# A change to a kernel

A Trainium2 kernel in raw Bass. Each change is traced through the code before it is run; then its result is given, and at the end why.

## The inputs

From the reference program:

~~~python
kernel_name = 'mk_prb_d1_jaxref_r8_2f543c'
~~~

The reference program's inputs, by name, type and shape:

~~~text
L0_attn_hidden_states: float32 [4, 512, 256]
L0_attn_Wq: float32 [256, 4096]
L0_attn_Wk: float32 [256, 512]
L0_attn_Wv: float32 [256, 512]
L0_attn_Wo: float32 [4096, 256]
L0_attn_q_norm_w: float32 [128]
L0_attn_k_norm_w: float32 [128]
L0_ffn_w_gating: float32 [2, 256, 1024]
L0_ffn_w_linear: float32 [1024, 256]
~~~

## The kernel

This version passes the check below. Parts that the changes do not touch are left out, as marked.

~~~python
from contextlib import ExitStack
import concourse.bass as bass
from concourse import mybir
F32 = mybir.dt.float32
F32R = mybir.dt.float32r
BF16 = mybir.dt.bfloat16
U16 = mybir.dt.uint16
U32 = mybir.dt.uint32
FP8 = mybir.dt.float8e4
ALU = mybir.AluOpType
ACT = mybir.ActivationFunctionType
P = 128
# ... lines 13 to 19 left out
def build(nc, x, wq, wk, wv, wo, q_w, k_w, w_gating, w_linear, cos_t, sin_t, ident, mask, out):
    B, S, C = x.shape
    D = q_w.shape[0]
    H = wq.shape[1] // D
    KV = wk.shape[1] // D
    G = H // KV
    CC = C // P
    NB = S // P
    F = w_gating.shape[2]
    FC = F // P
    NGROUP = B * KV
    NH = B * H
    NQ = H // 4
# ... lines 33 to 44 stand in the diff
        for kind, i, s in (("L", 0, 0), ("L", 1, 1), ("K", 0, 4), ("K", 1, 6), ("T", 0, 7), ("K", 2, 8), ("T", 1, 9),
                           ("K", 3, 10), ("T", 2, 11), ("V", 0, 12), ("T", 3, 13), ("V", 1, 14), ("V", 2, 15),
                           ("V", 3, 16)):
            at_step[s0 + s] = (kind, b, i)
    gate_step = [21, 54, 87, 107]
    for b in range(B):
        for i in range(2 * FC):
            at_step[gate_step[b] + i] = ("G", b, i)
        for i in range(2):
            at_step[gate_step[b] + 2 * FC + 2 + i] = ("D", b, i)
    slots = prologue + [at_step[t] for t in sorted(at_step)]
    order = {s: i for i, s in enumerate(slots)}
# ... lines 57 to 62 stand in the diff
    def units_with_low(u):
        return u - (u + 3) // 4
    def stage_dmas(s):
        kind, b, i = s
# ... lines 67 to 72 stand in the diff
    def gate_at(t):
        s = at_step.get(t)
        return (s[1], s[2] // 2) if s and s[0] == "G" and s[2] % 2 == 0 else None
    with ExitStack() as ctx:
        def sb(name, shape, dt=F32):
            return ctx.enter_context(nc.sbuf_tensor(name, shape, dt))
        def sem(name):
            return ctx.enter_context(nc.semaphore(name))
# ... lines 81 to 86 left out
        wkv_split = dram("wkv_split", [2, P, 2, CC, W4])
# ... lines 88 to 91 left out
        y_sb = sb("y_sb", [P, YR, NB, C])
        xnT_hi = sb("xnT_hi", [P, 2, CC, S], F32R)
        xnT_lo = sb("xnT_lo", [P, 2, CC, S], F32R)
        xnT8 = sb("xnT8", [P, 2, CC, S], FP8)
        xn = sb("xn", [P, 2, C])
        wq_sb = sb("wq_sb", [P, 2, 2, CC, W4], F32R)
# ... lines 98 to 101 left out
        q_hi = sb("q_hi", [P, 2, 4, 3 * P], F32R)
        q_lo = sb("q_lo", [P, 2, 4, 3 * P], F32R)
        rope_a = sb("rope_a", [P, W4])
        rope_b = sb("rope_b", [P, W4])
        k_square = sb("k_square", [P, 4, D], BF16)
        cq = sb("cq", [P, NB, D])
        sq = sb("sq", [P, NB, D])
        ck = sb("ck", [P, NB, D])
        sk = sb("sk", [P, NB, D])
# ... lines 111 to 124 left out
        idf = sb("idf", [P, P])
        maskf = sb("maskf", [P, S])
        bn = sb("bn", [P, NB, 6])
        mv = sb("mv", [P, NB, 2])
# ... lines 129 to 135 left out
        k_sumsq = sb("k_sumsq", [P, 4])
        k_rstd = sb("k_rstd", [P, 4])
# ... lines 138 to 160 left out
        wv0_hi = oT_hi[:].rearrange("p a (c n) -> p (a c) n", n=W4)
        wv0_lo = oT_lo[:].rearrange("p a (c n) -> p (a c) n", n=W4)
# ... lines 163 to 168 stand in the diff
        def psum(name):
            return ctx.enter_context(nc.psum_tensor(name, [P, 512], F32))
        bank_s = [psum("bank_s0"), psum("bank_s1")]
        bank_t = [psum("bank_t0"), psum("bank_t1")]
# ... lines 173 to 182 stand in the diff
        wk_hi_done, wk_lo_done, wv_hi_done, wv_lo_done = sem("wk_hi_done"), sem("wk_lo_done"), sem("wv_hi_done"), sem("wv_lo_done")
        wq_in, wq_out, wo_in, wo_out = sems("wq_in", 2), sems("wq_out", 2), sems("wo_in", WOR), sems("wo_out", WOR)
        wq_hi_done, wq_lo_done, wo_hi_done, wo_lo_done = sem("wq_hi_done"), sem("wq_lo_done"), sem("wo_hi_done"), sem("wo_lo_done")
        wf_in, wf_chain, wf_sum, wf_done = sems("wf_in", 2), sem("wf_chain"), sem("wf_sum"), sem("wf_done")
        kt_in, v_in = sems("kt_in", 2), sem("v_in")
        stage0_out, stage_out = sems("stage0_out", 4), sem("stage_out")
        tables_made = sem("tables_made")
        ln_chain, ln_rs, xn_ready = sem("ln_chain"), sem("ln_rs"), sem("xn_ready")
# ... lines 191 to 197 stand in the diff
        ffn_added, y_added, y_out = sem("ffn_added"), sem("y_added"), sem("y_out")
        q_ready, q_rope, q_sq, q_ms, q_pow = sem("q_ready"), sem("q_rope"), sem("q_sq"), sem("q_ms"), sem("q_pow")
        q_added, qT_ready, q_hi_done, q_lo_done = sem("q_added"), sem("qT_ready"), sem("q_hi_done"), sem("q_lo_done")
# ... lines 201 to 214 left out
        def heads_of(t):
            return t[:].rearrange("p (h d) -> p h d", d=D)
# ... lines 217 to 222 left out
        def _(sp):
# ... lines 224 to 235 left out
            def store_wq(q):
                sp.wait_ge(wq_hi_done, CC * (q + 1))
                sp.wait_ge(wq_lo_done, CC * (q + 1))
                sp.dma_start(wq_split[q].rearrange("p a c n -> p (a c n)"),
                             wq_sb[:, q % 2].rearrange("p a c n -> p (a c n)").bitcast(F32)).then_inc(wq_out[q % 2], 16)
# ... lines 241 to 259 left out
            def load_x(b):
                if b >= YR:
                    sp.wait_ge(y_out, 16 * (b - YR + 1))
                sp.dma_start(y_sb[:, b % YR], x_rows[b]).then_inc(x_in[b % YR], 16)
# ... lines 264 to 267 left out
            def load_wf(i):
                if i >= 2:
                    sp.wait_ge(wf_done, i - 1)
                if i < 8:
                    src, dst = wg_rows[:, i // 4, i // 2 % 2, (i % 2) * 512:(i % 2 + 1) * 512], w_stage[:, i % 2]
                else:
                    src, dst = wl_rows[:, (i - 8) * 2:(i - 8) * 2 + 2], w_stage[:, i % 2].rearrange("p (k n) -> p k n", k=2)
                sp.dma_start(dst, src).then_inc(wf_in[i % 2], 16)
            def load_kt(g):
                b = g // KV
                if g >= 2:
                    for i in range(NB):
# ... lines 280 to 286 stand in the diff
                             kt_split[g].rearrange("p a s -> p (a s)")).then_inc(kt_in[g % 2], 16)
                sp.dma_start(kt0_ring[:, g % 2], kt_first[g]).then_inc(kt_in[g % 2], 16)
            def load_v(g):
                b = g // KV
                if g >= 1:
                    sp.wait_ge(out_ready, G * g)
                if g == 0:
                    for i in range(4):
                        sp.wait_ge(stage0_out[i], 16 * stage0_total[i])
                elif g % KV == 0:
                    sp.wait_ge(stage_out, stores_before(("V", b, NB - 1)) + 16)
                sp.dma_start(v_cur[:].rearrange("p a j d -> p (a j d)").bitcast(F32),
                             v_split[g].rearrange("p a j d -> p (a j d)")).then_inc(v_in, 16)
# ... lines 300 to 306 stand in the diff
                    hi, lo = stage0_hi[:, r * W4:(r + 1) * W4], stage0_lo[:, r * W4:(r + 1) * W4]
                    f = kt0_stage if kind == "T" else v3_stage
                    done = stage0_out[r]
# ... lines 310 to 329 left out
            for j in range(NB):
                sp.dma_start(y_sb[:, 0, j], x_rows[0, :, j]).then_inc(x0_in[j], 16)
            sp.dma_start(wk_raw[:], wk_rows).then_inc(wk_in, 16)
            sp.dma_start(idf[:], ident).then_inc(ident_in, 16)
# ... lines 334 to 368 stand in the diff
                if 0 <= t - 2 < H:
# ... lines 370 to 379 stand in the diff
                    load_v(t // G)
# ... lines 381 to 386 stand in the diff
                        if b == 1:
                            sp.wait_ge(wkv_out, 16 * 4)
                        sp.dma_start(wkv[:].rearrange("p a c n -> p (a c n)").bitcast(F32),
                                     wkv_split[0].rearrange("p a c n -> p (a c n)")).then_inc(wkv_in, 16)
# ... lines 391 to 404 left out
        def _(pe):
            def three_pass(bank_ap, a_hi, a_lo, b_hi, b_lo, first, last):
                pe.matmul(bank_ap, a_hi, b_hi, start=first, stop=False)
                pe.matmul(bank_ap, a_hi, b_lo, start=False, stop=False)
                return pe.matmul(bank_ap, a_lo, b_hi, start=False, stop=last)
            def slot(s, outs):
# ... lines 411 to 433 stand in the diff
                        pe.wait_ge(wk_lo_done, CC)
                    elif b == 0:
                        pe.wait_ge(wv_hi_done, CC)
                        pe.wait_ge(wv_lo_done, CC)
                    else:
                        pe.wait_ge(wkv_in, 16 * (2 * b - (1 if kind == "K" else 0)))
                    w_hi, w_lo = (wv0_hi, wv0_lo) if b == 0 and kind == "V" else (wkv[:, 0], wkv[:, 1])
                    t = slice(i * P, (i + 1) * P)
                    for c in range(CC):
# ... lines 443 to 449 stand in the diff
                    if b == 0 and i == 0:
                        pe.wait_ge(wf_done, NWF)
                    for c in range(CC):
                        mm = pe.matmul(bank[:], wg8[:, i % 2 * CC + c, i // 2 * P:(i // 2 + 1) * P], xnT8[:, b % 2, c],
# ... lines 454 to 461 left out
            def q_proj(u):
# ... lines 463 to 465 left out
                if q < NQ:
                    pe.wait_ge(wq_hi_done, CC * (q + 1))
                    pe.wait_ge(wq_lo_done, CC * (q + 1))
                elif c == 0:
# ... lines 470 to 483 stand in the diff
                if not 0 <= u < NUNIT:
                    return
# ... lines 486 to 492 stand in the diff
                    return
                q, g, h = n // 4, n // G, n % 4
                bank = bank_s[i % 2]
# ... lines 496 to 502 left out
                    pe.wait_ge(min_done[i - 2], n + 1)
# ... lines 504 to 511 stand in the diff
                    w = (i + 1) * P
                    rows = slice((i - 1) * P, i * P)
                    mm = three_pass(bank[:, 0:w], q_hi[:, q % 2, h, rows], q_lo[:, q % 2, h, rows],
# ... lines 515 to 528 left out
            def weighted_values(n, t):
# ... lines 530 to 534 left out
                if n % G == 0:
# ... lines 536 to 542 stand in the diff
                               pT_lo[:, r, 4 * j * P:(3 * j + 4) * P], j == 0, False)
                mm = pe.matmul(bank_o[:, S - P:S], v3_cur[:], pT_last[:, r], start=False, stop=True)
                mm.then_inc(out_ready, 1)
            def out_proj(n):
# ... lines 547 to 564 left out
                mm.then_inc(wo_done, 1)
            def extra(t):
                if t in at_step:
                    slot(at_step[t], min(max(t - LAG + 1, 0), NH))
# ... lines 569 to 590 stand in the diff
            def body(t):
                q_proj(t + 4)
# ... lines 593 to 607 left out
        def _(dve):
# ... lines 609 to 621 left out
            def ln_variance(b):
                dve.wait_ge(ln_chain, 3 * b + 2)
# ... lines 624 to 637 stand in the diff
                    i = dve.tensor_scalar(norm_w[:, a], norm_w[:, a], -float(D) ** 0.5, None, ALU.mult)
# ... lines 639 to 648 stand in the diff
                to, fro = slice((part - 1) * 64, part * 64), slice((2 - part) * 64, (3 - part) * 64)
                return dve.tensor_tensor(heads_of(dst_b)[:, :, to], src[:, :, fro],
                                         s_tab[:, to].unsqueeze(1).broadcast_to([P, 4, 64]), ALU.mult)
            def q_rotate(u):
                if not 0 <= u < NUNIT:
                    return
                if u == 0:
                    dve.wait_ge(tables_made, 3)
                dve.wait_ge(q_ready, u + 1)
                if u > 0:
# ... lines 659 to 672 stand in the diff
                    return
# ... lines 674 to 677 left out
            def k_mean_square(b, c):
                m = NB * b + c
                dve.wait_ge(k_sq, m + 1)
# ... lines 681 to 697 stand in the diff
                    return
# ... lines 699 to 706 stand in the diff
                    dve.wait_ge(pT_ready[i], n - 1)
                dve.tensor_tensor_reduce(probs[:, r, tri(i)], bank_s[i % 2][:, 0:w], maskf[:, S - w:S],
                                         scale=q_scale[:, q % 2, i, n % 4:n % 4 + 1], scalar=NO_MIN, op0=ALU.add, op1=ALU.min,
                                         accum_out=exp_bias[:, r, i:i + 1]).then_inc(min_done[i], 1)
# ... lines 711 to 736 left out
            def slot_low(s):
                if s is None:
                    return
# ... lines 740 to 746 stand in the diff
                    dve.tensor_tensor(y, y, ffn_b[:, i], ALU.add).then_inc(ffn_added, 1)
# ... lines 748 to 754 stand in the diff
                    dve.tensor_tensor(xnT_lo[:, b % 2, :, t], bank[:].rearrange("p (c t) -> p c t", c=CC),
                                      xnT_hi[:, b % 2, :, t].bitcast(F32), ALU.subtract).then_inc(slot_lo, 1)
# ... lines 757 to 760 left out
            def wf_exponent(i):
                dve.wait_ge(wf_in[i % 2], 16 * (i // 2 + 1))
                dve.tensor_scalar(w_pow[:, i % 2].bitcast(U32), w_stage[:, i % 2].bitcast(U32), 0x7F800000, None,
                                  ALU.bitwise_and).then_inc(wf_chain, 1)
            def wf_magic(i):
                dve.wait_ge(wf_chain, 2 * i + 1)
                dve.tensor_scalar(w_pow[:, i % 2], w_pow[:, i % 2], E4M3_MIN_NORMAL, 1.5 * 2.0 ** 20, ALU.max,
                                  ALU.mult).then_inc(wf_chain, 1)
            def wf_round(i):
                dve.wait_ge(wf_sum, i + 1)
                dve.tensor_tensor(wf_target(i), w_stage[:, i % 2], w_pow[:, i % 2], ALU.subtract).then_inc(wf_done, 1)
            def act_first(b, hc, part):
                n = FC * b + hc
                if part == 0:
# ... lines 775 to 777 left out
                    if hc == 0 and b < B - 1:
                        dve.wait_ge(stage_out, stores_before(("V", b + 1, NB - 1)) + 16)
# ... lines 780 to 786 stand in the diff
                    dve.tensor_scalar(act_magic[:].bitcast(U16), act_b[:].bitcast(U16), 0x7F80, None, ALU.bitwise_and).then_inc(act_exp, 1)
            def act_second(b, hc, part):
# ... lines 789 to 800 left out
            def extra(t, part):
                for b in range(1, B):
# ... lines 803 to 814 left out
                    if t == H * b + LAG and part == 0:
                        add_batch(b - 1)
# ... lines 817 to 834 stand in the diff
# ... lines 835 to 842 left out
# ... lines 843 to 875 stand in the diff
# ... lines 876 to 896 left out
        def _(act):
            def p_blocks(t, r, i, w):
                return t[:, r].rearrange("p (k t) -> p k t", t=P)[:, i:i + 3 * (w - 1) + 1:3]
            def slot_high(s):
# ... lines 901 to 905 left out
                if kind == "L":
# ... lines 907 to 909 left out
                    src = bank[:].rearrange("p (c t) -> p c t", c=CC)
# ... lines 911 to 919 stand in the diff
                        p = staged.index(s)
# ... lines 921 to 948 left out
                else:
                    if b > 0:
                        act.wait_ge(ffn_added, 2 * b - 1 + i)
                    act.activation(ffn_b[:, i], bank[:], ACT.Copy).then_inc(slot_hi, 1)
            def heads_of_row(t):
# ... lines 954 to 965 stand in the diff
                    return
                act.wait_ge(q_rope, u + 1)
# ... lines 968 to 974 stand in the diff
                if not 0 <= u < NUNIT:
                    return
                act.wait_ge(qT_ready, u + 1)
                q, c = u // 4, u % 4
# ... lines 979 to 985 stand in the diff
# ... lines 986 to 1012 left out
            def wq_high(q, c):
                act.wait_ge(wq_in[q % 2], 16 * (q // 2 + 1))
                if q >= 2:
                    act.wait_ge(wq_out[q % 2], 16 * (q // 2))
                act.activation(wq_sb[:, q % 2, 0, c], wq_raw[:, c], ACT.Copy).then_inc(wq_hi_done, 1)
# ... lines 1018 to 1022 left out
            def weights_high(t):
# ... lines 1024 to 1026 left out
                if q < NQ and t % 4 in (1, 2):
# ... lines 1028 to 1034 stand in the diff
            def gate_tanh(b, hc):
                n = FC * b + hc
                act.wait_ge(g_arg, n + 1)
                act.activation(gate_t[:, n % 2], gate_t[:, n % 2], ACT.Tanh).then_inc(g_tanh, 1)
            def late(t):
                s = k_slot_after(t, 0)
                if s:
                    k_squares(s[1], s[2])
                g = gate_at(t)
                if g:
                    gate_square(*g)
                g = gate_at(t - 1)
                if g:
                    gate_tanh(*g)
# ... lines 1049 to 1084 stand in the diff
            def body(t):
                q_squares(t + 4)
# ... lines 1087 to 1102 left out
        def _(pool):
            def low_part(lo, raw, hi, done):
                pool.tensor_tensor(lo, raw, hi.bitcast(F32), ALU.subtract).then_inc(done, 1)
# ... lines 1106 to 1114 left out
            def q_power(u):
                if not 0 <= u < NUNIT:
                    return
                q, c = u // 4, u % 4
                pool.wait_ge(q_ms, u + 1)
                if q >= 2:
                    pool.wait_ge(min_done[c], 4 * (q - 1))
                pool.tensor_tensor(q_scale[:, q % 2, c], q_meansq[:, u % 2], neg_half[:], ALU.pow).then_inc(q_pow, 1)
            def k_power(b, c):
# ... lines 1124 to 1130 stand in the diff
                    return
                pool.wait_ge(q_rope, u + 1)
                pool.tensor_tensor(rope_a[:], rope_a[:], rope_b[:], ALU.add).then_inc(q_added, 1)
            def k_add(b, c):
                m = NB * b + c
                pool.wait_ge(k_rope, m + 1)
# ... lines 1137 to 1151 stand in the diff
                pool.wait_ge(inv_done, n + 1)
                p = probs[:, n % 2, tri(i)]
                pool.tensor_scalar(p, p, inv_sum[:, n % 2, i:i + 1], 1.0, ALU.mult, ALU.mult).then_inc(probs_ready[i], 1)
            def wf_add(i):
                pool.wait_ge(wf_chain, 2 * i + 2)
                pool.tensor_tensor(w_stage[:, i % 2], w_stage[:, i % 2], w_pow[:, i % 2], ALU.add).then_inc(wf_sum, 1)
            def gate_argument(b, hc):
                n = FC * b + hc
                t = gate_t[:, n % 2]
                pool.wait_ge(g_sq, n + 1)
# ... lines 1162 to 1173 stand in the diff
                g = gate_at(t - 1)
                if g:
                    gate_argument(*g)
                if 0 <= t - 2 < H:
                    wo_low(t - 2)
                q = t // 4 + 2
                if q < NQ and t % 4 in (2, 3):
# ... lines 1181 to 1212 stand in the diff
            wq_low(1, 1)
            def body(t):
# ... lines 1215 to 1217 left out
                normalise(t, 0)
# ... lines 1219 to 1226 stand in the diff
def kernel(L0_attn_hidden_states, L0_attn_Wq, L0_attn_Wk, L0_attn_Wv, L0_attn_Wo, L0_attn_q_norm_w,
# ... lines 1228 to 1231 left out
    S, D = L0_attn_hidden_states.shape[1], L0_attn_q_norm_w.shape[0]
# ... lines 1233 to 1235 left out
    sin_t = np.concatenate([-np.sin(angle), np.sin(angle)], axis=1).astype(np.float32)
    cos_t = cos_t.reshape(S // P, P, D).transpose(1, 0, 2)
    sin_t = sin_t.reshape(S // P, P, D).transpose(1, 0, 2)
# ... lines 1239 to 1252 left out
~~~

## The check

Each version is built for the chip and then run in the instruction-level simulator with its race detector on. The run must end, and the outputs must be finite and agree with the reference within bounds. A version can fail by a data race, a semaphore race, a deadlock, NaN or inf, wrong values, a read of memory that it has not written, or a refusal by the build. The simulator fills memory that was never written with NaN and refuses most reads of bytes that still belong to an earlier tile.

## Change 1, to the kernel above

~~~diff
--- before.py
+++ after.py
@@ -33,12 +33,10 @@
     NUNIT = NH
     W4 = 4 * D
     YR, WOR = 3, 3
-    NWF = (2 * CC * F + FC * C) // 512
     assert D == P and S == 512 and C == 256 and G == 8 and NB == 4 and KV == 4 and H == 32
     LAG = 3
     NSTEP = NH + LAG
-    prologue = [("L", 0, 0), ("L", 0, 1), ("K", 0, 0), ("K", 0, 1), ("T", 0, 0), ("K", 0, 2), ("T", 0, 1),
-                ("K", 0, 3), ("T", 0, 2), ("V", 0, 0), ("T", 0, 3), ("V", 0, 1), ("V", 0, 2), ("V", 0, 3)]
+    prologue = [("L", 0, 0), ("L", 0, 1)] + [(kind, 0, i) for kind in "KTV" for i in range(NB)]
     at_step = {}
     for b in range(1, B):
         s0 = 4 + 33 * (b - 1)
@@ -57,6 +55,7 @@
     step_of = {s: t for t, s in at_step.items()}
     low = [s[0] in "LT" or (s[0] == "V" and s[2] < NB - 1) for s in slots]
     lows = [sum(low[:i]) for i in range(len(slots) + 1)]
+    highs = [sum(1 for s in slots[:i] if s not in slots[2:2 + NB]) for i in range(len(slots) + 1)]
     staged = [s for s in slots if s[0] in "TV"]
     def slots_before(t):
         return len(prologue) + sum(1 for s in at_step if s < t)
@@ -67,6 +66,8 @@
         return (3 if i == 0 else 2) if kind == "T" else (1 if i == NB - 1 else 2)
     def stores_before(s):
         return 16 * sum(stage_dmas(o) for o in staged[:staged.index(s)] if o[1] > 0)
+    NWF = (2 * CC * F + FC * C) // 512
+    wf_at = {3 * i // 2: i for i in range(NWF)}
     def k_slot_after(t, d):
         s = at_step.get(t - d)
         return s if s and s[0] == "K" else None
@@ -163,6 +164,7 @@
         stage0_hi = pT_hi[:].rearrange("p a n -> p (a n)")
         stage0_lo = pT_lo[:].rearrange("p a n -> p (a n)")
         wk_raw, wv_raw = w_stage, w_pow
+        xn0_rest = k_rot[:].rearrange("p (j c) -> p j c", c=C)
         norm_w = probs[:, 0, 0:W4].rearrange("p (a d) -> p a d", d=D)
         kt0_stage = probs[:, 1, 0:W4]
         v3_stage = probs[:, 1, W4:2 * W4]
@@ -173,10 +175,14 @@
         bank_o = psum("bank_o")
         bank_q = psum("bank_q")
         bank_y = [psum("bank_y0"), psum("bank_y1")]
-        first_banks = [bank_o, bank_t[0], bank_t[1], bank_s[0], bank_s[1]]
+        kv0_banks = [bank_o, bank_t[0], bank_t[1], bank_s[0]]
+        q0_banks = [bank_q, bank_y[0], bank_y[1], bank_s[1]]
         def slot_bank(s):
-            i = order[s]
-            return first_banks[i % 5] if i < len(prologue) else bank_o
+            if order[s] >= len(prologue):
+                return bank_o
+            return q0_banks[s[2]] if s[0] == "L" else kv0_banks[s[2]]
+        def q_bank(u):
+            return q0_banks[u] if u < 4 else bank_q
         x_in, x0_in = sems("x_in", YR), sems("x0_in", NB)
         ident_in, consts_in, mask_in = sem("ident_in"), sem("consts_in"), sem("mask_in")
         wk_in, wv_in, wkv_in, wkv_out = sem("wk_in"), sem("wv_in"), sem("wkv_in"), sem("wkv_out")
@@ -191,7 +197,7 @@
         slot_ready, slot_hi, slot_lo = sem("slot_ready"), sem("slot_hi"), sem("slot_lo")
         neg_half_made = sem("neg_half_made")
         k_ms = sem("k_ms")
-        k_sq, k_pow, k_rope, k_added, k_scaled = sem("k_sq"), sem("k_pow"), sem("k_rope"), sem("k_added"), sem("k_scaled")
+        k_sq, k_pow, k_rope, k_added = sem("k_sq"), sem("k_pow"), sem("k_rope"), sem("k_added")
         g_sq, g_poly, g_arg, g_tanh = sem("g_sq"), sem("g_poly"), sem("g_arg"), sem("g_tanh")
         act_gelu, act_prod, act_exp, act_magic_done, act_sum, act_done = (sem("act_gelu"), sem("act_prod"), sem("act_exp"),
                                                                          sem("act_magic_done"), sem("act_sum"), sem("act_done"))
@@ -280,7 +286,7 @@
                         sp.wait_ge(scores_ready[i], G * (g - 1))
                 if g == 0:
                     for i in range(4):
-                        sp.wait_ge(stage0_out[i], 16 * (5 if i == 0 else 2))
+                        sp.wait_ge(stage0_out[i], 16 * stage_dmas(staged[i]))
                 elif g % KV == 0:
                     sp.wait_ge(stage_out, stores_before(("T", b, NB - 1)) + 16 * 2)
                 sp.dma_start(kt_ring[:, g % 2].rearrange("p a s -> p (a s)").bitcast(F32),
@@ -300,7 +306,7 @@
                 sp.dma_start(v3_cur[:], v_last[g]).then_inc(v_in, 16)
             def store_slot(s):
                 kind, b, i = s
-                sp.wait_ge(slot_hi, order[s] + 1)
+                sp.wait_ge(slot_hi, highs[order[s] + 1])
                 sp.wait_ge(slot_lo, lows[order[s] + 1])
                 if b == 0:
                     r = staged.index(s) % 4
@@ -334,35 +340,31 @@
             sp.dma_start(wq_raw[:], wq_rows[:, :, 0:W4]).then_inc(wq_in[0], 16)
             sp.dma_start(cq[:], cos_t).then_inc(consts_in, 16)
             sp.dma_start(sq[:], sin_t).then_inc(consts_in, 16)
-            for a, w in ((0, q_w), (2, k_w)):
-                row = w.rearrange("(o d) -> o d", o=1)
+            for h in range(2):
+                sp.dma_start(sk[:, :, h * 64:(h + 1) * 64], sin_t[:, :, (1 - h) * 64:(2 - h) * 64]).then_inc(consts_in, 16)
+            q_row, k_row_w = (w.rearrange("(o d) -> o d", o=1) for w in (q_w, k_w))
+            for a, row in ((0, q_row), (2, k_row_w), (3, k_row_w)):
                 sp.dma_start(norm_w[:, a], row.broadcast_to([P, D])).then_inc(consts_in, 16)
-                for h in range(2):
-                    sp.dma_start(norm_w[:, a + 1, h * 64:(h + 1) * 64],
-                                 row[:, (1 - h) * 64:(2 - h) * 64].broadcast_to([P, 64])).then_inc(consts_in, 16)
+            for h in range(2):
+                sp.dma_start(norm_w[:, 1, h * 64:(h + 1) * 64],
+                             q_row[:, (1 - h) * 64:(2 - h) * 64].broadcast_to([P, 64])).then_inc(consts_in, 16)
             sp.dma_start(wv_raw[:], wv_rows).then_inc(wv_in, 16)
             sp.dma_start(maskf[:, S - P:S], mask).then_inc(mask_in, 16)
-            load_x(1)
-            load_x(2)
             load_wq(1)
-            sp.wait_ge(wk_lo_done, CC)
+            for s in staged[:4]:
+                store_slot(s)
+            load_kt(0)
+            for s in staged[4:8]:
+                store_slot(s)
+            load_v(0)
             sp.wait_ge(wv_lo_done, CC)
             load_wf(0)
             load_wf(1)
-            for s in staged[:5]:
-                store_slot(s)
-            load_kt(0)
-            for s in staged[5:8]:
-                store_slot(s)
-            load_v(0)
-            store_wq(0)
-            store_wq(1)
-            for i, (t, done) in enumerate(((wkv[:, 0], wk_hi_done), (wkv[:, 1], wk_lo_done))):
-                sp.wait_ge(done, CC)
-                sp.dma_start(wkv_split[0, :, i], t.bitcast(F32)).then_inc(wkv_out, 16)
-            for i, (t, done) in enumerate(((wv0_hi, wv_hi_done), (wv0_lo, wv_lo_done))):
-                sp.wait_ge(done, CC)
-                sp.dma_start(wkv_split[1, :, i], t.bitcast(F32)).then_inc(wkv_out, 16)
+            def store_wkv(i):
+                hi, lo, done = ((wkv[:, 0], wkv[:, 1], (wk_hi_done, wk_lo_done)), (wv0_hi, wv0_lo, (wv_hi_done, wv_lo_done)))[i]
+                for a, t in ((0, hi), (1, lo)):
+                    sp.wait_ge(done[a], CC)
+                    sp.dma_start(wkv_split[i, :, a], t.bitcast(F32)).then_inc(wkv_out, 16)
             def body(t):
                 if t % 4 == 0 and t // 4 + 2 < NUNIT // 4:
                     load_wq(t // 4 + 2)
@@ -370,10 +372,10 @@
                     store_wo(t - 2)
                 if 0 <= t - 1 < NH:
                     load_wo(t - 1)
-                if t % 4 == 3 and t // 4 + 2 < NQ:
-                    store_wq(t // 4 + 2)
-                if t + 2 < NWF:
-                    load_wf(t + 2)
+                if t % 4 == 0 and 2 <= t // 4 + 1 < NQ:
+                    store_wq(t // 4 + 1)
+                if t - 1 in wf_at and wf_at[t - 1] + 2 < NWF:
+                    load_wf(wf_at[t - 1] + 2)
                 if t % G == G // 2 and t // G + 1 < NGROUP:
                     load_kt(t // G + 1)
                 if t % G == LAG - 1 and G <= t < NH:
@@ -381,6 +383,16 @@
                 s = at_step.get(t - 1)
                 if s and s[0] in "TV":
                     store_slot(s)
+                if t == 1:
+                    store_wkv(1)
+                    store_wq(0)
+                if t == 2:
+                    store_wkv(0)
+                    load_x(1)
+                if t == 3:
+                    store_wq(1)
+                if t == 4:
+                    load_x(2)
                 for b in range(1, B):
                     if t == step_of["K", b, 0] - 2:
                         sp.wait_ge(act_prod, FC * (b - 1))
@@ -411,23 +423,24 @@
                 kind, b, i = s
                 bank, k = slot_bank(s), order[s]
                 if k >= len(prologue):
-                    pe.wait_ge(slot_hi, k)
+                    pe.wait_ge(slot_hi, highs[k])
                     pe.wait_ge(slot_lo, lows[k])
                     if outs > 0:
                         pe.wait_ge(oT_lo_done, outs)
-                elif k >= 5:
-                    pe.wait_ge(slot_hi, k - 4)
-                    pe.wait_ge(slot_lo, lows[k - 4])
+                elif kind == "V":
+                    pe.wait_ge(slot_hi, highs[order["T", 0, i] + 1])
+                    pe.wait_ge(slot_lo, lows[order["T", 0, i] + 1])
                 if kind == "L":
                     if b == 0 and i == 0:
                         pe.wait_ge(ident_in, 16)
                     pe.wait_ge(xn_ready, 2 * b + i + 1)
                     for c in range(CC):
                         for j in range(2):
-                            mm = pe.transpose(bank[:, (2 * c + j) * P:(2 * c + j + 1) * P], xn[:, j, c * P:(c + 1) * P], idf[:])
+                            src = xn0_rest if b == 0 and i == 1 else xn
+                            mm = pe.transpose(bank[:, (2 * c + j) * P:(2 * c + j + 1) * P], src[:, j, c * P:(c + 1) * P], idf[:])
                 elif kind in "KV":
                     half = order["L", b, i // 2]
-                    pe.wait_ge(slot_hi, half + 1)
+                    pe.wait_ge(slot_hi, highs[half + 1])
                     pe.wait_ge(slot_lo, lows[half + 1])
                     if b == 0 and kind == "K":
                         pe.wait_ge(wk_hi_done, CC)
@@ -443,7 +456,7 @@
                         mm = three_pass(bank[:], xnT_hi[:, b % 2, c, t], xnT_lo[:, b % 2, c, t], w_hi[:, c], w_lo[:, c],
                                         c == 0, c == CC - 1)
                 elif kind == "T":
-                    pe.wait_ge(k_scaled, NB * b + i + 1)
+                    pe.wait_ge(k_added, NB * b + i + 1)
                     for h in range(KV):
                         mm = pe.transpose(bank[:, h * P:(h + 1) * P], k_rot[:, h * D:(h + 1) * D], idf[:])
                 elif kind == "G":
@@ -470,14 +483,17 @@
                     pe.wait_ge(wq_in[q % 2], 16 * (q // 2 + 1))
                 if u % H < 4:
                     half = order["L", b, c // 2]
-                    pe.wait_ge(slot_hi, half + 1)
+                    pe.wait_ge(slot_hi, highs[half + 1])
                     pe.wait_ge(slot_lo, lows[half + 1])
-                if u > 0:
+                if u < 2:
+                    pe.wait_ge(slot_hi, u + 1)
+                    pe.wait_ge(slot_lo, u + 1)
+                if u >= 4:
                     pe.wait_ge(q_hi_done, u)
                     pe.wait_ge(q_lo_done, units_with_low(u))
                 t = slice(c * P, (c + 1) * P)
                 for k in range(CC):
-                    mm = three_pass(bank_q[:], xnT_hi[:, b % 2, k, t], xnT_lo[:, b % 2, k, t], wq_sb[:, q % 2, 0, k],
+                    mm = three_pass(q_bank(u)[:], xnT_hi[:, b % 2, k, t], xnT_lo[:, b % 2, k, t], wq_sb[:, q % 2, 0, k],
                                     wq_sb[:, q % 2, 1, k], k == 0, k == CC - 1)
                 mm.then_inc(q_ready, 1)
             def q_transposes(u):
@@ -486,7 +502,7 @@
                 pe.wait_ge(q_added, u + 1)
                 pe.wait_ge(q_sq, u + 1)
                 for h in range(4):
-                    mm = pe.transpose(bank_q[:, h * P:(h + 1) * P], rope_a[:, h * D:(h + 1) * D], idf[:])
+                    mm = pe.transpose(q_bank(u)[:, h * P:(h + 1) * P], rope_a[:, h * D:(h + 1) * D], idf[:])
                 mm.then_inc(qT_ready, 1)
             def scores(n, i):
                 if not 0 <= n < NH:
@@ -504,8 +520,10 @@
                 elif n > 0:
                     pe.wait_ge(min_done[i + 2], n)
                 else:
-                    pe.wait_ge(slot_hi, len(prologue))
+                    pe.wait_ge(slot_hi, highs[len(prologue)])
                     pe.wait_ge(slot_lo, lows[len(prologue)])
+                    pe.wait_ge(q_hi_done, 4)
+                    pe.wait_ge(q_lo_done, units_with_low(4))
                 if i == 0:
                     mm = pe.matmul(bank[:, 0:P], q0[:, q % 2, h], kt0_ring[:, g % 2], start=True, stop=True)
                 else:
@@ -536,7 +554,7 @@
                     pe.wait_ge(v_in, 32 * (g + 1))
                 if n > 0:
                     pe.wait_ge(oT_lo_done, n)
-                pe.wait_ge(slot_hi, slots_before(t))
+                pe.wait_ge(slot_hi, highs[slots_before(t)])
                 pe.wait_ge(slot_lo, lows[slots_before(t)])
                 for j in range(NB - 1):
                     three_pass(bank_o[:, j * P:S], v_cur[:, 0, j], v_cur[:, 1, j], pT_hi[:, r, 4 * j * P:(3 * j + 4) * P],
@@ -569,22 +587,22 @@
             slot(("L", 0, 0), 0)
             slot(("L", 0, 1), 0)
             slot(("K", 0, 0), 0)
+            slot(("K", 0, 1), 0)
             q_proj(0)
-            slot(("K", 0, 1), 0)
+            slot(("K", 0, 2), 0)
+            slot(("K", 0, 3), 0)
+            q_proj(1)
+            q_proj(2)
+            q_proj(3)
             slot(("T", 0, 0), 0)
             q_transposes(0)
-            q_proj(1)
-            slot(("K", 0, 2), 0)
             slot(("T", 0, 1), 0)
             q_transposes(1)
-            q_proj(2)
-            slot(("K", 0, 3), 0)
             slot(("T", 0, 2), 0)
             q_transposes(2)
-            q_proj(3)
-            slot(("V", 0, 0), 0)
             slot(("T", 0, 3), 0)
             q_transposes(3)
+            slot(("V", 0, 0), 0)
             slot(("V", 0, 1), 0)
             slot(("V", 0, 2), 0)
             slot(("V", 0, 3), 0)
@@ -624,14 +642,16 @@
                 dve.tensor_scalar(ln_var[:, b % 2], mv[:, :, 1], LN_EPS, None, ALU.add).then_inc(ln_chain, 1)
             def centre(b, r):
                 dve.wait_ge(ln_rs, b + 1)
-                if b > 0 or r > 0:
+                if b > 1 or b == 1 and r == 1:
                     dve.wait_ge(slot_ready, order[("L", b, 0) if r else ("L", b - 1, 1)] + 1)
+                dst = xn0_rest if b == 0 and r == 1 else xn
                 for j in range(2):
-                    i = dve.tensor_scalar(xn[:, j], y_sb[:, b % YR, 2 * r + j], mv[:, 2 * r + j, 0:1],
+                    i = dve.tensor_scalar(dst[:, j], y_sb[:, b % YR, 2 * r + j], mv[:, 2 * r + j, 0:1],
                                           ln_rstd[:, b % 2, 2 * r + j:2 * r + j + 1], ALU.subtract, ALU.mult)
                 i.then_inc(xn_ready, 1)
             def rope_tables():
-                dve.wait_ge(consts_in, 16 * 8)
+                dve.wait_ge(consts_in, 16 * 9)
+                dve.memset(maskf[:, 0:S - P], 0.0)
                 def over_blocks(a):
                     return norm_w[:, a].unsqueeze(1).broadcast_to([P, NB, D])
                 for a in (2, 3):
@@ -639,10 +659,9 @@
                 i.then_inc(tables_made, 1)
                 dve.wait_ge(tables_made, 1)
                 dve.tensor_tensor(ck[:], cq[:], over_blocks(2), ALU.mult)
-                dve.tensor_tensor(sk[:], sq[:], over_blocks(3), ALU.mult).then_inc(tables_made, 1)
+                dve.tensor_tensor(sk[:], sk[:], over_blocks(3), ALU.mult).then_inc(tables_made, 1)
                 dve.tensor_tensor(cq[:], cq[:], over_blocks(0), ALU.mult)
                 dve.tensor_tensor(sq[:], sq[:], over_blocks(1), ALU.mult).then_inc(tables_made, 1)
-                dve.memset(maskf[:, 0:S - P], 0.0)
             def rotate(dst_a, dst_b, src, c_tab, s_tab, part):
                 if part == 0:
                     return dve.tensor_tensor(heads_of(dst_a), src, c_tab.unsqueeze(1).broadcast_to([P, 4, D]), ALU.mult)
@@ -659,14 +678,14 @@
                     dve.wait_ge(qT_ready, u)
                 c = u % 4
                 for part in range(2):
-                    rotate(rope_a, rope_b, heads_of(bank_q), cq[:, c], sq[:, c], part)
-                rotate(rope_a, rope_b, heads_of(bank_q), cq[:, c], sq[:, c], 2).then_inc(q_rope, 1)
+                    rotate(rope_a, rope_b, heads_of(q_bank(u)), cq[:, c], sq[:, c], part)
+                rotate(rope_a, rope_b, heads_of(q_bank(u)), cq[:, c], sq[:, c], 2).then_inc(q_rope, 1)
             def q_low(u):
                 if not 0 <= u < NUNIT or u % 4 == 0:
                     return
                 dve.wait_ge(q_hi_done, u + 1)
                 t = slice((u % 4 - 1) * P, u % 4 * P)
-                dve.tensor_tensor(q_lo[:, u // 4 % 2, :, t], heads_of(bank_q), q_hi[:, u // 4 % 2, :, t].bitcast(F32),
+                dve.tensor_tensor(q_lo[:, u // 4 % 2, :, t], heads_of(q_bank(u)), q_hi[:, u // 4 % 2, :, t].bitcast(F32),
                                   ALU.subtract).then_inc(q_lo_done, 1)
             def q_mean_square(u):
                 if not 0 <= u < NUNIT:
@@ -681,17 +700,19 @@
                 if m > 0:
                     dve.wait_ge(k_pow, m)
                 dve.tensor_scalar(k_meansq[:], k_sumsq[:], RMS_EPS * D, None, ALU.add).then_inc(k_ms, 1)
-            def k_rotate(b, c, parts):
+            def k_rotate(b, c, part):
                 m = NB * b + c
-                if parts[0] == 0:
+                if part == 0:
                     if m == 0:
                         dve.wait_ge(tables_made, 2)
-                    dve.wait_ge(slot_hi, order["K", b, c] + 1)
+                    dve.wait_ge(k_pow, m + 1)
                     if m > 0:
                         dve.wait_ge(k_added, m)
-                for part in parts:
-                    i = rotate(k_a, k_b, k_row[:], ck[:, c], sk[:, c], part)
-                if parts[-1] == 2:
+                src = heads_of(kv0_banks[c]) if b == 0 else k_row[:]
+                dst, tab = (k_a, ck) if part == 0 else (k_b, sk)
+                for h in range(KV):
+                    i = dve.scalar_tensor_tensor(dst[:, h * D:(h + 1) * D], src[:, h], k_rstd[:, h:h + 1], tab[:, c], ALU.mult, ALU.mult)
+                if part == 1:
                     i.then_inc(k_rope, 1)
             def masked_min(n, i):
                 if not 0 <= n < NH:
@@ -699,8 +720,8 @@
                 w, r, q = (i + 1) * P, n % 2, n // 4
                 if n == 0:
                     dve.wait_ge(mask_in, 16)
-                    dve.wait_ge(stage0_out[0], 16 * 5)
-                    dve.wait_ge(stage0_out[3], 16 * 3)
+                    for r in range(4):
+                        dve.wait_ge(stage0_out[r], 16 * sum(stage_dmas(s) for s in staged[r:8:4]))
                 dve.wait_ge(scores_ready[i], n + 1)
                 dve.wait_ge(q_pow, 4 * q + i + 1)
                 if n >= 2:
@@ -740,7 +761,7 @@
                 kind, b, i = s
                 k = order[s]
                 if kind == "D":
-                    dve.wait_ge(slot_hi, k + 1)
+                    dve.wait_ge(slot_hi, highs[k + 1])
                     if b < B - 1:
                         dve.wait_ge(y_added, b + 1)
                     y = y_sb[:, b % YR, 2 * i:2 * i + 2].rearrange("p j c -> p (j c)")
@@ -748,7 +769,7 @@
                     return
                 if not low[k]:
                     return
-                dve.wait_ge(slot_hi, k + 1)
+                dve.wait_ge(slot_hi, highs[k + 1])
                 bank = slot_bank(s)
                 if kind == "L":
                     t = slice(2 * i * P, (2 * i + 2) * P)
@@ -780,7 +801,7 @@
                     dve.scalar_tensor_tensor(act_b[:], gate_t[:, n % 2], 1.0, gate_b[:, n % 3], ALU.add, ALU.mult).then_inc(act_gelu, 1)
                 elif part == 1:
                     dve.wait_ge(act_gelu, n + 1)
-                    dve.wait_ge(slot_hi, order["G", b, 2 * hc + 1] + 1)
+                    dve.wait_ge(slot_hi, highs[order["G", b, 2 * hc + 1] + 1])
                     dve.tensor_tensor(act_b[:], act_b[:], up_b[:, n % 2], ALU.mult).then_inc(act_prod, 1)
                 else:
                     dve.wait_ge(act_prod, n + 1)
@@ -817,18 +838,18 @@
                 s = k_slot_after(t, 1)
                 if s:
                     if part == 0:
-                        k_rotate(s[1], s[2], (0,))
-                    elif part == 1:
-                        k_rotate(s[1], s[2], (1, 2))
-                    else:
                         k_mean_square(s[1], s[2])
-                if t < NWF + 1:
-                    if part == 0 and t > 0:
-                        wf_round(t - 1)
-                    if part == 1 and t < NWF:
-                        wf_exponent(t)
-                    if part == 2 and t < NWF:
-                        wf_magic(t)
+                    elif part == 2:
+                        k_rotate(s[1], s[2], 0)
+                s = k_slot_after(t, 2)
+                if s and part == 0:
+                    k_rotate(s[1], s[2], 1)
+                if part == 0 and t - 1 in wf_at:
+                    wf_round(wf_at[t - 1])
+                if part == 1 and t in wf_at:
+                    wf_exponent(wf_at[t])
+                if part == 2 and t in wf_at:
+                    wf_magic(wf_at[t])
                 g = gate_at(t - 3)
                 if g:
                     act_second(g[0], g[1], part)
@@ -843,33 +864,40 @@
             ln_variance(0)
             centre(0, 0)
             centre(0, 1)
+            for c in range(CC):
+                dve.wait_ge(wk_hi_done, c + 1)
+                dve.tensor_tensor(wkv[:, 1, c], wk_raw[:, c], wkv[:, 0, c].bitcast(F32), ALU.subtract).then_inc(wk_lo_done, 1)
             slot_low(("L", 0, 0))
             slot_low(("L", 0, 1))
             rope_tables()
-            k_rotate(0, 0, (0, 1, 2))
             k_mean_square(0, 0)
             q_rotate(0)
+            k_rotate(0, 0, 0)
+            k_rotate(0, 0, 1)
+            k_mean_square(0, 1)
             q_mean_square(0)
-            k_rotate(0, 1, (0, 1, 2))
-            k_mean_square(0, 1)
+            k_rotate(0, 1, 0)
+            k_rotate(0, 1, 1)
+            k_mean_square(0, 2)
             slot_low(("T", 0, 0))
             q_rotate(1)
             q_mean_square(1)
-            k_rotate(0, 2, (0, 1, 2))
-            k_mean_square(0, 2)
+            k_rotate(0, 2, 0)
+            k_rotate(0, 2, 1)
+            k_mean_square(0, 3)
             slot_low(("T", 0, 1))
             q_low(1)
+            k_rotate(0, 3, 0)
+            k_rotate(0, 3, 1)
             q_rotate(2)
             q_mean_square(2)
-            k_rotate(0, 3, (0, 1, 2))
-            k_mean_square(0, 3)
             slot_low(("T", 0, 2))
             q_low(2)
+            slot_low(("T", 0, 3))
             q_rotate(3)
             q_mean_square(3)
+            q_low(3)
             slot_low(("V", 0, 0))
-            slot_low(("T", 0, 3))
-            q_low(3)
             slot_low(("V", 0, 1))
             slot_low(("V", 0, 2))
             def body(t):
@@ -911,9 +939,7 @@
                     act.activation(xnT8[:, b % 2, :, t], src, ACT.Copy, saturate=False)
                     act.activation(xnT_hi[:, b % 2, :, t], src, ACT.Copy).then_inc(slot_hi, 1)
                 elif kind == "K":
-                    m = NB * b + i
-                    if m > 0:
-                        act.wait_ge(k_rope, m)
+                    act.wait_ge(k_rope, NB * b + i)
                     act.activation(heads_of_row(k_row), bank[:], ACT.Copy).then_inc(slot_hi, 1)
                 elif kind in "TV":
                     if b == 0:
@@ -954,12 +980,16 @@
                 return t[:].rearrange("p h d -> p (h d)")
             def k_squares(b, c):
                 m = NB * b + c
-                act.wait_ge(slot_hi, order["K", b, c] + 1)
+                if b == 0:
+                    act.wait_ge(slot_ready, order["K", b, c] + 1)
+                else:
+                    act.wait_ge(slot_hi, highs[order["K", b, c] + 1])
                 if m > 0:
                     act.wait_ge(k_ms, m)
                     act.wait_ge(k_sq, m)
+                src = heads_of(kv0_banks[c]) if b == 0 else k_row[:]
                 for h in range(KV):
-                    i = act.activation(k_square[:, h], k_row[:, h], ACT.Square, accum_out=k_sumsq[:, h:h + 1])
+                    i = act.activation(k_square[:, h], src[:, h], ACT.Square, accum_out=k_sumsq[:, h:h + 1])
                 i.then_inc(k_sq, 1)
             def q_squares(u):
                 if not 0 <= u < NUNIT:
@@ -968,7 +998,7 @@
                 if u >= 2:
                     act.wait_ge(q_ms, u - 1)
                 for h in range(4):
-                    q = bank_q[:, h * D:(h + 1) * D]
+                    q = q_bank(u)[:, h * D:(h + 1) * D]
                     i = act.activation(q, q, ACT.Square, accum_out=q_sumsq[:, u % 2, h:h + 1])
                 i.then_inc(q_sq, 1)
             def q_high(u):
@@ -979,7 +1009,7 @@
                 if q >= 2:
                     act.wait_ge(scores_ready[c], 4 * (q - 1))
                 dst = q0[:, q % 2] if c == 0 else q_hi[:, q % 2, :, (c - 1) * P:c * P]
-                act.activation(dst, heads_of(bank_q), ACT.Copy).then_inc(q_hi_done, 1)
+                act.activation(dst, heads_of(q_bank(u)), ACT.Copy).then_inc(q_hi_done, 1)
             def softmax_exp(n, i):
                 if not 0 <= n < NH:
                     return
@@ -1028,7 +1058,7 @@
                     wq_high(q, t % 4 - 1)
             def gate_square(b, hc):
                 n = FC * b + hc
-                act.wait_ge(slot_hi, order["G", b, 2 * hc] + 1)
+                act.wait_ge(slot_hi, highs[order["G", b, 2 * hc] + 1])
                 if n >= 2:
                     act.wait_ge(act_gelu, n - 1)
                 act.activation(gate_t[:, n % 2], gate_b[:, n % 3], ACT.Square).then_inc(g_sq, 1)
@@ -1049,36 +1079,32 @@
             act.wait_ge(wk_in, 16)
             for c in range(CC):
                 act.activation(wkv[:, 0, c], wk_raw[:, c], ACT.Copy).then_inc(wk_hi_done, 1)
+            wq_high(0, 0)
+            wq_high(0, 1)
             slot_high(("L", 0, 0))
             slot_high(("L", 0, 1))
-            wq_high(0, 0)
-            wq_high(0, 1)
-            slot_high(("K", 0, 0))
             k_squares(0, 0)
+            k_squares(0, 1)
+            q_squares(0)
+            k_squares(0, 2)
+            slot_high(("T", 0, 0))
+            k_squares(0, 3)
+            q_high(0)
             act.wait_ge(wv_in, 16)
             for c in range(CC):
                 act.activation(wv0_hi[:, c], wv_raw[:, c], ACT.Copy).then_inc(wv_hi_done, 1)
-            q_squares(0)
-            slot_high(("K", 0, 1))
-            k_squares(0, 1)
-            slot_high(("T", 0, 0))
-            q_high(0)
+            q_squares(1)
+            slot_high(("T", 0, 1))
+            q_high(1)
+            slot_high(("T", 0, 2))
+            q_squares(2)
+            q_high(2)
+            slot_high(("T", 0, 3))
             wq_high(1, 0)
             wq_high(1, 1)
-            q_squares(1)
-            slot_high(("K", 0, 2))
-            k_squares(0, 2)
-            slot_high(("T", 0, 1))
-            q_high(1)
-            q_squares(2)
-            slot_high(("K", 0, 3))
-            k_squares(0, 3)
-            slot_high(("T", 0, 2))
-            q_high(2)
             q_squares(3)
+            q_high(3)
             slot_high(("V", 0, 0))
-            slot_high(("T", 0, 3))
-            q_high(3)
             slot_high(("V", 0, 1))
             slot_high(("V", 0, 2))
             slot_high(("V", 0, 3))
@@ -1124,7 +1150,7 @@
                 m = NB * b + c
                 pool.wait_ge(k_ms, m + 1)
                 if m > 0:
-                    pool.wait_ge(k_scaled, m)
+                    pool.wait_ge(k_rope, m)
                 pool.tensor_tensor(k_rstd[:], k_meansq[:], neg_half[:], ALU.pow).then_inc(k_pow, 1)
             def q_add(u):
                 if not 0 <= u < NUNIT:
@@ -1137,15 +1163,11 @@
                 if m > 0:
                     s = ("T", b, c - 1) if c else ("T", b - 1, NB - 1)
                     pool.wait_ge(slot_ready, order[s] + 1)
-                pool.tensor_tensor(k_rot[:], k_a[:], k_b[:], ALU.add).then_inc(k_added, 1)
-            def k_scale(b, c):
-                m = NB * b + c
-                pool.wait_ge(k_added, m + 1)
-                pool.wait_ge(k_pow, m + 1)
-                for h in range(KV):
-                    k = k_rot[:, h * D:(h + 1) * D]
-                    i = pool.tensor_scalar(k, k, k_rstd[:, h:h + 1], 1.0, ALU.mult, ALU.mult)
-                i.then_inc(k_scaled, 1)
+                else:
+                    pool.wait_ge(slot_ready, 2)
+                a, r, k = heads_of(k_a), heads_of(k_b), heads_of(k_rot)
+                pool.tensor_tensor(k[:, :, 0:64], a[:, :, 0:64], r[:, :, 64:128], ALU.add)
+                pool.tensor_tensor(k[:, :, 64:128], a[:, :, 64:128], r[:, :, 0:64], ALU.add).then_inc(k_added, 1)
             def normalise(n, i):
                 if not 0 <= n < NH:
                     return
@@ -1162,12 +1184,16 @@
                 pool.tensor_scalar(t, t, GELU_C2, GELU_C1, ALU.mult, ALU.add).then_inc(g_poly, 1)
                 pool.wait_ge(g_poly, n + 1)
                 pool.tensor_tensor(t, t, gate_b[:, n % 3], ALU.mult).then_inc(g_arg, 1)
-            def extra(t):
+            def late(t):
                 s = k_slot_after(t, 2)
                 if s:
+                    k_add(s[1], s[2])
+                if t in wf_at:
+                    wf_add(wf_at[t])
+            def extra(t):
+                s = k_slot_after(t, 1)
+                if s:
                     k_power(s[1], s[2])
-                    k_add(s[1], s[2])
-                    k_scale(s[1], s[2])
                 for b in range(1, B):
                     if t == step_of["L", b, 0] - 2:
                         ln_power(b)
@@ -1181,32 +1207,25 @@
                     wq_low(q, t % 4 - 2)
             pool.wait_ge(neg_half_made, 1)
             ln_power(0)
-            for c in range(CC):
-                pool.wait_ge(wk_hi_done, c + 1)
-                low_part(wkv[:, 1, c], wk_raw[:, c], wkv[:, 0, c], wk_lo_done)
             wq_low(0, 0)
             wq_low(0, 1)
             k_power(0, 0)
+            q_add(0)
             k_add(0, 0)
-            k_scale(0, 0)
-            q_add(0)
+            k_power(0, 1)
             q_power(0)
+            k_add(0, 1)
+            k_power(0, 2)
+            q_add(1)
+            k_add(0, 2)
+            k_power(0, 3)
+            q_power(1)
+            k_add(0, 3)
+            q_add(2)
+            q_power(2)
             for c in range(CC):
                 pool.wait_ge(wv_hi_done, c + 1)
                 low_part(wv0_lo[:, c], wv_raw[:, c], wv0_hi[:, c], wv_lo_done)
-            k_power(0, 1)
-            k_add(0, 1)
-            k_scale(0, 1)
-            q_add(1)
-            q_power(1)
-            k_power(0, 2)
-            k_add(0, 2)
-            k_scale(0, 2)
-            q_add(2)
-            q_power(2)
-            k_power(0, 3)
-            k_add(0, 3)
-            k_scale(0, 3)
             q_add(3)
             q_power(3)
             wq_low(1, 0)
@@ -1219,8 +1238,7 @@
                 normalise(t, 1)
                 normalise(t, 2)
                 q_power(t + 4)
-                if t < NWF:
-                    wf_add(t)
+                late(t)
             for t in range(NSTEP):
                 body(t)
 _INS = ["x", "wq", "wk", "wv", "wo", "q_w", "k_w", "w_gating", "w_linear", "cos_t", "sin_t", "ident", "mask"]
~~~

### Trace

1. The hunks, in order.
   - Prologue order becomes L, L, K0-3, T0-3, V0-3. `highs` counts the slots that still increment `slot_hi`. `NWF` moves and `wf_at` spaces the weight work.
   - `xn0_rest` is a view of `k_rot`. Banks are `kv0_banks` and `q0_banks`, with `q_bank(u)`. `k_scaled` goes.
   - SP: `stage0_out` counts, `highs` waits, nine constants with swapped `sk` loads, reordered stores and loads.
   - PE: slot waits, L(0,1) source, T on `k_added`, q banks, an extra wait in `scores`, a new prologue order.
   - DVE: `centre` target, `rope_tables`, `k_rotate` on PSUM with `k_rstd`, `masked_min` waits, low part of wk, new order.
   - ACT: no K slot copy for batch 0, squares from PSUM, new order.
   - Pool: `k_add` in two halves, `k_scale` removed, `late`, new order.

2. `highs` against increments. `slots[2:6]` are K0-3. ACT increments `slot_hi` for L0, L1, T0-3, V0-3, giving 1 to 10. `highs[order+1]` is 1, 2, then 3 for T0, 6 for T3, 10 for V3. `lows` is 1, 2, 3-6, 7-9, and DVE issues L0, L1, T0-3, V0-2 in that order. The counts agree.

3. Banks. L0 uses bank_q and L1 bank_y0. `q_proj(0)` and `q_proj(1)` wait for both counts at `u + 1`, which cover those readers. Units 2 and 3 take bank_y1 and bank_s1, first used there. T i reuses the bank of K i and waits `k_added`, which follows `k_rope`, `k_pow`, `k_ms` and `k_sq`, so the ACT and DVE readers of K are both finished. V i waits for T i high and low.

4. Do the attention banks meet leftover q readers? The `else` branch of `scores` waits `q_hi_done` 4 and `q_lo_done` `units_with_low(4)` = 4 - 7//4 = 3, exactly units 1, 2, 3. Output projection into bank_y is behind it on PE. `q_proj(4)` waits the same counts through `u >= 4`. Covered.

5. `k_rot` as LN scratch. `centre(0, 1)` writes it, `xn_ready` 2 admits the L(0,1) transposes, and `k_add(0,0)` waits `slot_ready` 2, which is L0 plus L1. Reader before writer holds.

6. Constants. DMAs are cq, sq, two for sk, three whole `norm_w` rows and two halves: 9, matching `16 * 9`. The rotation: output low half = a_low + r_high, where r_high = k_high * rstd * sin_low * w_high. The old form used k_high * sin_low * rotated weight low, the same w_high. The upper half is symmetric. Removing `k_scale` is balanced by `k_rstd` in both products, and `k_rotate` waits `k_pow` m+1. The next `k_power` overwrites `k_rstd` only after `k_rope` m.

7. Could the interleaved prologue deadlock? Unit 0: ACT squares K0, DVE forms k_ms 1, pool gives k_pow 1. DVE `q_rotate(0)` feeds `q_add(0)`, `k_rotate(0,0)` raises `k_rope` 1, then pool runs `k_add(0,0)` and `k_power(0,1)`. ACT `k_squares(0,1)` needs `slot_ready` 4, k_ms 1 and its own k_sq 1. A middle trip: ACT `slot_high(T0)` precedes `k_squares(0,3)`, and T0 needs k_added 1 only. The last: T3 needs k_rotate(0,3), which DVE issues before unit 2, behind `q_low(1)`, which needs `q_high(1)`. That sits after T1 on ACT, and T1 needs k_added 2. No cycle shows.

8. SP. `load_kt(0)` waits 16 times 3, 2, 2, 2 for T0-3, matching four stores issued first. `load_wf(0)` overwrites `w_stage`, which is `wk_raw`. The removed `wk_lo_done` wait is implied, because a stored T slot follows K matmuls that waited for it. `wf_at` has keys 0, 1, 3, 4, 6 and so on. The load of i+2 is issued at key+1, where DVE rounds i, so `wf_done` i+1 arrives.

9. `masked_min`. The code first binds `w, r, q = (i + 1) * P, n % 2, n // 4`. For n = 0 the changed lines are `for r in range(4):` with `dve.wait_ge(stage0_out[r], 16 * sum(stage_dmas(s) for s in staged[r:8:4]))`. The totals are 5, 4, 4, 3 DMAs, all achievable. Does the loop variable matter afterwards? A Python loop leaves `r` at 3, where it should be 0. The following lines up to the reduce are the waits on `scores_ready[i]`, `q_pow` and, for n >= 2 only, `pT_ready[i]`. None rebinds `r`.

10. The reduce then writes `probs[:, r, tri(i)]` and `exp_bias[:, r, i:i + 1]` with r = 3. For n = 0 this holds for i = 0, 1, 2 and 3, since the branch runs on every call. At n = 1, r is 1, and at the last head it is again n % 2. Only the first head is wrong.

11. Is index 3 inside the tensor? The allocation lines of `probs` and `exp_bias` are left out. The printed users address two ring slots: `normalise` uses `probs[:, n % 2, tri(i)]`, `inv_sum[:, n % 2, ...]` goes with it, and `norm_w` sits in `probs[:, 0]`, the stages in `probs[:, 1]`. With a ring of two, slot 3 lies outside the tensor. If the ring were deeper, slot 0 would still miss the head 0 scores: `norm_w` covers only columns 0 to 511 of it, while tri spans 128 * (1+2+3+4) = 1280 columns. `softmax_exp` and `normalise` for n = 0 use slot 0, so the rest, unwritten, would be read, first by `softmax_exp`. Both readings end in an access out of bounds or a read of unwritten bytes.

12. Weighing. Steps 2 to 8 close the new banks, counts and aliases. Step 9 is certain on every schedule and arises while the kernel is being constructed, before any race could appear. A strict builder might report the index as its own refusal, but the nature of the fault is an access outside `probs`. The forecast is an out-of-bounds access from the reused name `r` in `masked_min`.

Verdict before the run: it reads memory that it has not written, or goes out of bounds (chance of passing: 3 in 100).

### Result

The version was refused by the build.

~~~text
IndexError: index 3 for dimension 1 is out of range [0, 2) for [128, 2, 1280]. Note bass does not support negative indexing.
  line 625, in build: @block.vector
  line 922, in _: body(t)
  line 905, in body: masked_min(t, 1)
  line 729, in masked_min: dve.tensor_tensor_reduce(probs[:, r, tri(i)], bank_s[i % 2][:, 0:w], maskf[:, S - w:S],
~~~

## Trying a fix

Step 9 found it, and step 11 the ring: index 3 is the leftover `r`, and [0, 2) is dimension 1 of the [128, 2, 1280] `probs` at line 729. The repair keeps all four waits under another loop name; no other printed loop repeats the slip.

~~~diff
--- before.py
+++ after.py
@@ -721,6 +721,6 @@
                 if n == 0:
                     dve.wait_ge(mask_in, 16)
-                    for r in range(4):
-                        dve.wait_ge(stage0_out[r], 16 * sum(stage_dmas(s) for s in staged[r:8:4]))
+                    for ring in range(4):
+                        dve.wait_ge(stage0_out[ring], 16 * sum(stage_dmas(s) for s in staged[ring:8:4]))
                 dve.wait_ge(scores_ready[i], n + 1)
                 dve.wait_ge(q_pow, 4 * q + i + 1)
~~~

With the loop name changed, `r` stays `n % 2`, so head 0 writes slot 0 of `probs` and `exp_bias`, the slot that `normalise` reads. The four waits keep their totals of 5, 4, 4 and 3 DMAs, all issued before `body`, so no new count arises. The remaining risk is a second fault that the build error hid, such as a left-out wait on `wkv_out` against the moved stores; the trace found the printed counts consistent. Chance of passing: 90 in 100.

The patched version deadlocked.

~~~text
DeadlockException: Deadlock detected!
simulate(): machine quiescent with 40 timeline(s) still parked — deadlock:
  core 0 I-1233: parked on DeviceAcquire { device: Engine { engine: PE, component: WAIT_STAGE }, role: OTHER, parts: DeviceParts { mask: 65535, mode: 0 } }
  core 0 I-1233: parked on SemWait { wait: SyncWait { sync_type: semaphore, id: 205, ant_name: Some("pT_lo_done0"), wait_mode: sem_ge_imm, wait_value: Some(2), wait_reg: None }, receive_overhead_ns: 29 }
  core 0 I-1234: parked on DeviceAcquire { device: Engine { engine: PE, component: WAIT_STAGE }, role: OTHER, parts: DeviceParts { mask: 65535, mode: 0 } }
  core 0 I-1235: parked on DeviceAcquire { device: Engine { engine: PE, component: WAIT_STAGE }, role: OTHER, parts: DeviceParts { mask: 65535, mode: 0 } }
[cut]
~~~

### A second try, on top of the first

The first try cured the index; the build now passes, and a deadlock that it hid shows. The printed lines are cut: PE waits for `pT_lo_done0` 2, and the rest of the circle is missing. Change 1 moved `load_x(1)` from SP's prologue to `t == 2`. There it follows `store_wo(0)`, which likely waits for `wo_low(0)`. Pool issues that at step 2 behind `ln_power(1)`, which likely needs DVE's statistics of the x that `load_x(1)` brings. It also follows `load_wf(3)`, which waits for `wf_done` 2 from DVE's `wf_round(1)` at step 2, likely behind those statistics too. The load must precede both waits. At `t == 1` it would still follow `load_wf(2)`, so it goes after `load_wf(1)`, before `body`. `load_x(2)` serves step 37 and stays.

~~~diff
--- before.py
+++ after.py
@@ -361,4 +361,5 @@
             load_wf(0)
             load_wf(1)
+            load_x(1)
             def store_wkv(i):
                 hi, lo, done = ((wkv[:, 0], wkv[:, 1], (wk_hi_done, wk_lo_done)), (wv0_hi, wv0_lo, (wv_hi_done, wv_lo_done)))[i]
@@ -389,5 +390,4 @@
                 if t == 2:
                     store_wkv(0)
-                    load_x(1)
                 if t == 3:
                     store_wq(1)
~~~

`load_x(1)` has no wait of its own, since `YR` is 3, and every wait before it in SP's prologue is met by the other engines' prologues or by SP's own earlier stores, so DVE and Pool can pass the batch 1 normalisation. The order of the constants and stage stores stays, and no count changes. The risk is another circle in left-out lines, such as `wq_high(2, 0)` at step 1 waiting for `store_wq(0)` behind `load_wf(2)`, or a wait on `wkv_out`. Chance of passing: 77 in 100.

The patched version passed the check.

The run confirms both edits together, though not on a chip. The rename alone removed the refusal and left the deadlock; adding the move of `load_x(1)` removed that. The patch cures both faults without adding a wait. It gives up the delay of that load to step 2, while `load_x(2)` keeps its delay. Which circle held the engines is not confirmed, since what `store_wo` waits for and the place of DVE's statistics were guesses at left-out lines.

## Why change 1 failed

Two rules meet in the refusal. In Python a loop variable stays bound after its loop. The build checks a plain integer index against the tensor's dimension when the operand is formed. Before the change the two waits on `stage0_out` were written out without a loop, which left `r` at `n % 2`.

The second fault is one of order. An engine issues its instructions in program order, so a load placed behind a wait cannot be issued until that wait is met. If another engine can meet the wait only after it has the loaded data, neither proceeds. The deadlock with the load at step 2 and the pass with it before `body` bear this out. The exact waits in the circle likely lie in left-out lines. Before the change `load_x(1)` stood in SP's prologue, ahead of every wait in `body`.

On a chip. The build refuses this version, so no program exists and nothing reaches a chip.

The trace in hindsight. Steps 9 and 10 reached the cause of the refusal, and step 11 the ring of two. The step that got the kind of failure wrong is 12, which said "A strict builder might report the index as its own refusal, but the nature of the fault is an access outside `probs`." It assumed that the access would live long enough to be made. The printed code shows otherwise: `n`, `i` and `r` are plain Python integers, so the build is the first place where the index can be judged. Step 12 itself noted that the fault arises "while the kernel is being constructed", which pointed to a refusal by the build.

Step 12 also said that steps 2 to 8 close the new banks, counts and aliases. That left the order of SP's moved instructions open. Step 7 looked for a deadlock in the prologue alone, and step 8 followed the `load_wf` waits without asking what stands behind them in SP's queue. Its conclusion "so `wf_done` i+1 arrives" does not follow from DVE having that round in its order, because DVE can be held before it reaches the round. The printed hunks show `load_x(1)` after the store and the loads of step 2, while Pool issues `ln_power(1)` at that same step before `wo_low(0)`.

To carry over. When a change adds a Python loop inside a function that builds instructions, check whether its variable rebinds a name that a later operand uses as an index. If that index is a static integer outside a printed or inferred dimension, expect the build to refuse it rather than a fault in the simulator. When a change moves a load later in an engine's queue, list the waits that now stand before it, and check that none of them needs the loaded data, directly or through what stands earlier in another engine's queue.
